# Boundary zeros of the decay buffer for a selective scan that covers four state rows per instruction, within a fused bidirectional Mamba and MoE kernel

A Trainium2 kernel in raw Bass, reviewed for correctness before it was run.

## The reference

~~~python
import numpy as np
import jax
import jax.numpy as jnp
def _softmax(x, axis=-1):
    return jax.nn.softmax(x, axis=axis)
def _gelu(x):
    return jax.nn.gelu(x, approximate=True)
def _silu(x):
    return jax.nn.silu(x)
def _sigmoid(x):
    return jax.nn.sigmoid(x)
def _layernorm(x, axis=-1, eps=1e-05):
    m = jnp.mean(x, axis=axis, keepdims=True)
    v = jnp.var(x, axis=axis, keepdims=True)
    return (x - m) / jnp.sqrt(v + eps)
def _scatter_add(tgt, idx, src, axis=0):
    return tgt.at[idx].add(src)
def _segment_sum(src, seg, n):
    return jax.ops.segment_sum(src, seg, n)
kernel_name = 'mk_prb_d1_jaxref_r8_3e673c'
def setup_inputs(seed: int=0):
    np.random.seed(seed)
    _w = jnp.asarray
    def _L0_attn_setup():
        import jax, jax.numpy as jnp
        from jax import lax
        import numpy as np
        D_MODEL, D_STATE, D_CONV, EXPAND = (128, 16, 4, 2)
        D_INNER = EXPAND * D_MODEL
        DT_RANK = (D_MODEL + 15) // 16
        B, L = (2, 256)
        def layernorm(x, g, b, eps=1e-05):
            mu = jnp.mean(x, -1, keepdims=True)
            var = jnp.mean((x - mu) ** 2, -1, keepdims=True)
            return (x - mu) * lax.rsqrt(var + eps) * g + b
        def mamba(x, in_w, conv_w, conv_b, x_w, dt_w, dt_b, A_log, Dp, out_w):
            Bb, Ll, _ = x.shape
            xz = x @ in_w.T
            xi, z = jnp.split(xz, 2, axis=-1)
            xc = jnp.transpose(xi, (0, 2, 1))
            xc = lax.conv_general_dilated(xc, conv_w[:, None, :], (1,), [(D_CONV - 1, 0)], dimension_numbers=('NCH', 'OIH', 'NCH'), feature_group_count=D_INNER)
            xc = xc + conv_b[None, :, None]
            xi = jax.nn.silu(jnp.transpose(xc, (0, 2, 1)))
            dbc = xi @ x_w.T
            dt, Bm, Cm = jnp.split(dbc, [DT_RANK, DT_RANK + D_STATE], axis=-1)
            delta = jax.nn.softplus(dt @ dt_w.T + dt_b)
            A = -jnp.exp(A_log)
            def step(h, inp):
                d_t, B_t, C_t, u_t = inp
                dA = jnp.exp(d_t[..., None] * A)
                h = h * dA + (d_t * u_t)[..., None] * B_t[:, None, :]
                y = jnp.einsum('bdn,bn->bd', h, C_t)
                return (h, y)
            h0 = jnp.zeros((Bb, D_INNER, D_STATE), x.dtype)
            _, ys = lax.scan(step, h0, (jnp.swapaxes(delta, 0, 1), jnp.swapaxes(Bm, 0, 1), jnp.swapaxes(Cm, 0, 1), jnp.swapaxes(xi, 0, 1)))
            y = jnp.swapaxes(ys, 0, 1) + xi * Dp
            y = y * jax.nn.silu(z)
            return y @ out_w.T
        key = jax.random.key(seed)
        ks = jax.random.split(key, 20)
        s = lambda fan: 1.0 / np.sqrt(fan)
        def mamba_params(k):
            kk = jax.random.split(k, 8)
            return dict(in_w=jax.random.normal(kk[0], (2 * D_INNER, D_MODEL)) * s(D_MODEL), conv_w=jax.random.normal(kk[1], (D_INNER, D_CONV)) * s(D_CONV), conv_b=jnp.zeros((D_INNER,)), x_w=jax.random.normal(kk[2], (DT_RANK + 2 * D_STATE, D_INNER)) * s(D_INNER), dt_w=jax.random.normal(kk[3], (D_INNER, DT_RANK)) * s(DT_RANK), dt_b=jax.random.normal(kk[4], (D_INNER,)) * 0.1, A_log=jnp.log(jnp.arange(1, D_STATE + 1, dtype=jnp.float32))[None, :] * jnp.ones((D_INNER, 1)), D=jnp.ones((D_INNER,)), out_w=jax.random.normal(kk[5], (D_MODEL, D_INNER)) * s(D_INNER))
        f = mamba_params(ks[1])
        b = mamba_params(ks[2])
        inp = {'x': jax.random.normal(ks[0], (B, L, D_MODEL)), 'ln_g': jnp.ones((D_MODEL,)), 'ln_b': jnp.zeros((D_MODEL,)), 'combine_w': jax.random.normal(ks[3], (D_MODEL, 2 * D_MODEL)) * s(2 * D_MODEL), 'combine_b': jnp.zeros((D_MODEL,))}
        for name, p in (('f', f), ('b', b)):
            for k2, v in p.items():
                inp[f'{name}_{k2}'] = v
        return inp
    _L0_attn_in = _L0_attn_setup()
    def _L0_ffn_setup():
        import jax, jax.numpy as jnp
        import numpy as np
        S, B, H, I, E = (64, 2, 128, 352, 8)
        key = jax.random.key(seed)
        ks = jax.random.split(key, 5)
        return {'hidden_states': jax.random.normal(ks[0], (S, B, H), dtype=jnp.float32), 'router_w': jax.random.normal(ks[1], (E, H), dtype=jnp.float32) * 0.02, 'gate_w': jax.random.normal(ks[2], (E, I, H), dtype=jnp.float32) * 0.02, 'up_w': jax.random.normal(ks[3], (E, I, H), dtype=jnp.float32) * 0.02, 'down_w': jax.random.normal(ks[4], (E, H, I), dtype=jnp.float32) * 0.02}
    _L0_ffn_in = _L0_ffn_setup()
    _d = {'L0_attn_x': _L0_attn_in['x'], 'L0_attn_ln_g': _L0_attn_in['ln_g'], 'L0_attn_ln_b': _L0_attn_in['ln_b'], 'L0_attn_combine_w': _L0_attn_in['combine_w'], 'L0_attn_combine_b': _L0_attn_in['combine_b'], 'L0_attn_f_in_w': _L0_attn_in['f_in_w'], 'L0_attn_f_conv_w': _L0_attn_in['f_conv_w'], 'L0_attn_f_conv_b': _L0_attn_in['f_conv_b'], 'L0_attn_f_x_w': _L0_attn_in['f_x_w'], 'L0_attn_f_dt_w': _L0_attn_in['f_dt_w'], 'L0_attn_f_dt_b': _L0_attn_in['f_dt_b'], 'L0_attn_f_A_log': _L0_attn_in['f_A_log'], 'L0_attn_f_D': _L0_attn_in['f_D'], 'L0_attn_f_out_w': _L0_attn_in['f_out_w'], 'L0_attn_b_in_w': _L0_attn_in['b_in_w'], 'L0_attn_b_conv_w': _L0_attn_in['b_conv_w'], 'L0_attn_b_conv_b': _L0_attn_in['b_conv_b'], 'L0_attn_b_x_w': _L0_attn_in['b_x_w'], 'L0_attn_b_dt_w': _L0_attn_in['b_dt_w'], 'L0_attn_b_dt_b': _L0_attn_in['b_dt_b'], 'L0_attn_b_A_log': _L0_attn_in['b_A_log'], 'L0_attn_b_D': _L0_attn_in['b_D'], 'L0_attn_b_out_w': _L0_attn_in['b_out_w'], 'L0_ffn_router_w': _L0_ffn_in['router_w'], 'L0_ffn_gate_w': _L0_ffn_in['gate_w'], 'L0_ffn_up_w': _L0_ffn_in['up_w'], 'L0_ffn_down_w': _L0_ffn_in['down_w']}
    _x0 = _d['L0_attn_x']
    _d['L0_attn_x'] = jax.random.normal(jax.random.fold_in(jax.random.key(seed), 1), (8, 512, 128), dtype=_x0.dtype)
    del _x0
    return _d
def reference(L0_attn_x, L0_attn_ln_g, L0_attn_ln_b, L0_attn_combine_w, L0_attn_combine_b, L0_attn_f_in_w, L0_attn_f_conv_w, L0_attn_f_conv_b, L0_attn_f_x_w, L0_attn_f_dt_w, L0_attn_f_dt_b, L0_attn_f_A_log, L0_attn_f_D, L0_attn_f_out_w, L0_attn_b_in_w, L0_attn_b_conv_w, L0_attn_b_conv_b, L0_attn_b_x_w, L0_attn_b_dt_w, L0_attn_b_dt_b, L0_attn_b_A_log, L0_attn_b_D, L0_attn_b_out_w, L0_ffn_router_w, L0_ffn_gate_w, L0_ffn_up_w, L0_ffn_down_w):
    def _L0_attn_ref(x, ln_g, ln_b, combine_w, combine_b, f_in_w, f_conv_w, f_conv_b, f_x_w, f_dt_w, f_dt_b, f_A_log, f_D, f_out_w, b_in_w, b_conv_w, b_conv_b, b_x_w, b_dt_w, b_dt_b, b_A_log, b_D, b_out_w):
        import jax, jax.numpy as jnp
        from jax import lax
        import numpy as np
        D_MODEL, D_STATE, D_CONV, EXPAND = (128, 16, 4, 2)
        D_INNER = EXPAND * D_MODEL
        DT_RANK = (D_MODEL + 15) // 16
        B, L = (2, 256)
        def layernorm(x, g, b, eps=1e-05):
            mu = jnp.mean(x, -1, keepdims=True)
            var = jnp.mean((x - mu) ** 2, -1, keepdims=True)
            return (x - mu) * lax.rsqrt(var + eps) * g + b
        def mamba(x, in_w, conv_w, conv_b, x_w, dt_w, dt_b, A_log, Dp, out_w):
            Bb, Ll, _ = x.shape
            xz = x @ in_w.T
            xi, z = jnp.split(xz, 2, axis=-1)
            xc = jnp.transpose(xi, (0, 2, 1))
            xc = lax.conv_general_dilated(xc, conv_w[:, None, :], (1,), [(D_CONV - 1, 0)], dimension_numbers=('NCH', 'OIH', 'NCH'), feature_group_count=D_INNER)
            xc = xc + conv_b[None, :, None]
            xi = jax.nn.silu(jnp.transpose(xc, (0, 2, 1)))
            dbc = xi @ x_w.T
            dt, Bm, Cm = jnp.split(dbc, [DT_RANK, DT_RANK + D_STATE], axis=-1)
            delta = jax.nn.softplus(dt @ dt_w.T + dt_b)
            A = -jnp.exp(A_log)
            def step(h, inp):
                d_t, B_t, C_t, u_t = inp
                dA = jnp.exp(d_t[..., None] * A)
                h = h * dA + (d_t * u_t)[..., None] * B_t[:, None, :]
                y = jnp.einsum('bdn,bn->bd', h, C_t)
                return (h, y)
            h0 = jnp.zeros((Bb, D_INNER, D_STATE), x.dtype)
            _, ys = lax.scan(step, h0, (jnp.swapaxes(delta, 0, 1), jnp.swapaxes(Bm, 0, 1), jnp.swapaxes(Cm, 0, 1), jnp.swapaxes(xi, 0, 1)))
            y = jnp.swapaxes(ys, 0, 1) + xi * Dp
            y = y * jax.nn.silu(z)
            return y @ out_w.T
        residual = x
        xn = layernorm(x, ln_g, ln_b)
        out_f = mamba(xn, f_in_w, f_conv_w, f_conv_b, f_x_w, f_dt_w, f_dt_b, f_A_log, f_D, f_out_w)
        out_b = mamba(xn[:, ::-1], b_in_w, b_conv_w, b_conv_b, b_x_w, b_dt_w, b_dt_b, b_A_log, b_D, b_out_w)[:, ::-1]
        out = jnp.concatenate([out_f, out_b], axis=-1) @ combine_w.T + combine_b
        return out + residual
    def _L0_ffn_ref(hidden_states, router_w, gate_w, up_w, down_w):
        import jax, jax.numpy as jnp
        import numpy as np
        S, B, H, I, E = (64, 2, 128, 352, 8)
        router_logits = jnp.einsum('sbh,eh->sbe', hidden_states, router_w)
        routing_indices = jnp.argmax(router_logits, axis=-1)
        out = jnp.zeros_like(hidden_states)
        for e in range(E):
            mask = (routing_indices == e)[..., None]
            xe = jnp.where(mask, hidden_states, 0.0)
            g = jnp.einsum('sbh,ih->sbi', xe, gate_w[e])
            u = jnp.einsum('sbh,ih->sbi', xe, up_w[e])
            ye = jnp.einsum('sbi,hi->sbh', jax.nn.silu(g) * u, down_w[e])
            out = out + jnp.where(mask, ye, 0.0)
        return out
    x = L0_attn_x
    xn = _layernorm(x, axis=-1)
    x = x + _L0_attn_ref(xn, L0_attn_ln_g, L0_attn_ln_b, L0_attn_combine_w, L0_attn_combine_b, L0_attn_f_in_w, L0_attn_f_conv_w, L0_attn_f_conv_b, L0_attn_f_x_w, L0_attn_f_dt_w, L0_attn_f_dt_b, L0_attn_f_A_log, L0_attn_f_D, L0_attn_f_out_w, L0_attn_b_in_w, L0_attn_b_conv_w, L0_attn_b_conv_b, L0_attn_b_x_w, L0_attn_b_dt_w, L0_attn_b_dt_b, L0_attn_b_A_log, L0_attn_b_D, L0_attn_b_out_w) + _L0_ffn_ref(xn, L0_ffn_router_w, L0_ffn_gate_w, L0_ffn_up_w, L0_ffn_down_w)
    return x
_drawn_inputs = setup_inputs
def setup_inputs(seed=0):
    import zlib
    import numpy as np
    out = dict(_drawn_inputs(seed))
    spreads = {'L0_attn_ln_g': (1.0, 0.2),
     'L0_attn_ln_b': (0.0, 0.367),
     'L0_attn_combine_b': (0.0, 0.596),
     'L0_attn_f_conv_b': (0.0, 0.7),
     'L0_attn_f_D': (1.0, 0.573),
     'L0_attn_b_conv_b': (0.0, 0.688),
     'L0_attn_b_D': (1.0, 0.6)}
    factors = {'L0_attn_f_dt_b': 13.412,
     'L0_attn_b_dt_b': 13.769,
     'L0_ffn_router_w': 8.0,
     'L0_ffn_gate_w': 8.0,
     'L0_ffn_up_w': 8.0,
     'L0_ffn_down_w': 8.0,
     'L0_attn_f_A_log': 6.144,
     'L0_attn_b_A_log': 4.557}
    for name, (base, spread) in spreads.items():
        noise = np.random.default_rng([zlib.crc32(name.encode()), seed]).standard_normal(out[name].shape)
        drawn = base * np.exp(spread * noise) if base else spread * noise
        out[name] = jnp.asarray(drawn.astype(out[name].dtype))
    for name, factor in factors.items():
        out[name] = (out[name] * factor).astype(out[name].dtype)
    return out
~~~

## The kernel before

This version read memory that it had not written, or went out of bounds:

~~~text
RuntimeError: Attempt to read data for sbuf tensor dA (id: 35) accessed memory that's partially uninitialized
~~~

Parts that the change does not touch are left out, as marked.

~~~python
import concourse.bass as bass
from concourse import mybir
from contextlib import ExitStack
F32 = mybir.dt.float32
I32 = mybir.dt.int32
U32 = mybir.dt.uint32
ALU = mybir.AluOpType
ACT = mybir.ActivationFunctionType
AX_X = mybir.AxisListType.X
P = 128
NB, L, H = 8, 512, 128
KB = L // P
NBLK = NB * KB
DI, DS, DR, NTAP = 256, 16, 8, 4
NDBC = DR + 2 * DS
G, DD = 4, 32
R = DS // G
J = DI // DD
RH = 2
NSTEP = J * R // RH
UNITS = 2 * NB
E, IF, IFP = 8, 352, 384
NCH = IFP // P
NTILE = NBLK + E - 1
EPS = 1e-5
LAST = UNITS * NSTEP
NP = 3
NA, NH = 3, 8
LEAD = 4
LATE = 2
NW = 3
C_ON_DVE = (LAST - 5, LAST - 3, LAST - 1)
C_ID, C_TRI, C_SEL, C_IOTA, C_THR, C_NOTFIRST, C_TILE = 0, 128, 256, 288, 296, 328, 584
C_SPREAD = C_TILE + NTILE
C_END = C_SPREAD + 4 * P
NCOL = 14
# ... lines 37 to 65 left out
STEPS = max(LAST + 4, late_step(NB - 1) + 1, out_step(NB - 1, 5) + 1, gather_step(NB - 1) + 9)
# ... lines 67 to 72 left out
def mamba_moe_kernel(nc, x, in_wT, conv_wT, x_wT, dt_wT, A_log, out_w, comb_wT, comb_b,
                     col_vectors, router_wT, gate_up, down, consts, out):
    ctx = ExitStack()
    with ctx:
        def sb(name, shape, dt=F32):
            return ctx.enter_context(nc.sbuf_tensor(name, shape, dt))
        def sem(name):
            return ctx.enter_context(nc.semaphore(name))
        def sems(name, n):
            return [sem(f"{name}{i}") for i in range(n)]
        def dram(name, shape, dt=F32):
            return nc.dram_tensor(name, shape, dt, kind="Internal").ap()
# ... lines 85 to 120 left out
        C_rep = sb("C_rep", [P, 2, R, L])
        dA = sb("dA", [P, NA, R * L + 1])
        hs = sb("hs", [P, NH, RH * L])
        yg = sb("yg", [P, 2, 2, L])
        base_in = sb("base_in", [P, KB, H])
# ... lines 126 to 139 left out
        def bank(name):
            return ctx.enter_context(nc.psum_tensor(name, [P, 512], F32))
        Y, F, DU, M = bank("y"), bank("front"), bank("du_spread"), bank("moe")
        in_b = ctx.enter_context(nc.psum_tensor("in_b", [P, R * L], F32))
# ... lines 144 to 182 left out
        act_first, act_thf, act_xsT, act_ys = sem("act_first"), sem("act_thf"), sem("act_xsT"), sem("act_ys")
        dve_const, dve_win, dve_diag, dve_wout = sem("dve_const"), sem("dve_win"), sem("dve_diag"), sem("dve_wout")
        dve_norm, dve_shift = sem("dve_norm"), sem("dve_shift")
        dve_delta, dve_du = sem("dve_delta"), sem("dve_du")
# ... lines 187 to 191 left out
        N_PREFIX = 6
        N_POS, N_TILE_EXPERT = 19, 22
# ... lines 194 to 341 left out
        def tensor_program(e):
# ... lines 343 to 429 left out
            def sum_states(u, p, rh):
                m = NSTEP * u + 4 * p
                wait_c(e, m + 2 + rh)
                for r in range(RH):
                    for w in range(2):
                        c = (2 * p + w) % 4
                        i = e.matmul(Y[c * DD:(c + 1) * DD, :], sel, hs[:, (m + 2 * w + rh) % NH, r * L:(r + 1) * L],
                                     start=False, stop=(rh == 1 and r == RH - 1), skip_group_check=True)
                if rh:
                    i.then_inc(pe_y, 1)
            def bias_mm(b):
# ... lines 441 to 444 left out
                if b == 0:
                    e.wait_ge(dve_const, 1)
                e.matmul(F[:, :].rearrange("p (k h) -> p k h", k=KB), ones[0:1, :],
                         comb_bias[:, :].unsqueeze(1).broadcast_to([1, KB, H]),
# ... lines 449 to 550 left out
        def scalar_program(e):
# ... lines 552 to 582 left out
            def turned_x(b):
                e.wait_ge(pe_x_turned, b + 1)
                if b == 0:
                    e.wait_ge(dve_const, 4)
                    e.wait_ge(in_front, 64)
                if b >= 2:
# ... lines 589 to 621 left out
            def decay(m):
# ... lines 623 to 627 left out
                if m == 0:
                    e.wait_ge(act_A, 2)
                    e.wait_ge(dve_const, 5)
                if m >= 2 * NA and m % 2 == 0:
                    e.wait_ge(dve_scan, m - 2 * NA + 2)
                src = delta_rep[:, q % NP, jj, 1:L] if d == 0 else delta_rep[:, q % NP, jj, 0:L - 1]
                for r in range(RH * rh, RH * rh + RH):
                    i = e.activation(dA[:, m // 2 % NA, r * L + 1:(r + 1) * L], src, ACT.Exp,
                                     scale=A_sb[:, d, 2 * p + jj, r:r + 1])
                i.then_inc(act_decay, 1)
            e.wait_ge(in_rest, 112)
            e.activation(A_sb[:, :, :, :], A_sb[:, :, :, :], ACT.Exp).then_inc(act_A, 1)
            e.wait_ge(act_A, 1)
            e.mul(A_sb[:, :, :, :], A_sb[:, :, :, :], -1.0).then_inc(act_A, 1)
            norm_two(0)
            turned_x(0)
            xi_act(0, 0)
            xi_act(0, 1)
            z_act(0, 0)
            z_act(0, 1)
            dbc_out(0)
            dt_out(0, 0)
            dt_out(0, 1)
            softplus(0)
            for j in range(2):
                e.wait_ge(pe_first, j + 1)
                e.copy(delta_rep[:, 0, j, :], (F, M)[j][:, :]).then_inc(act_first, 1)
            for m in range(LEAD):
                decay(m)
            for m in range(STEPS):
                for n in tiles_at(m, 10, 1):
                    if n:
                        e.wait_ge(pe_down, n)
                        if n >= 3:
                            e.wait_ge(out_ys[(n - 1) % 2], 16 * ((n - 1) // 2))
                        e.copy(ys[:, (n - 1) % 2, :], M[:, IFP:IFP + H]).then_inc(act_ys, 1)
                if m == F0 + 6:
                    e.wait_ge(pe_xs, 1)
                    e.copy(xsT[:, 0, :], M[:, IFP:IFP + P]).then_inc(act_xsT, 1)
                for n in tiles_at(m, 9):
                    e.wait_ge(pe_gate, n + 1)
                    e.wait_ge(pe_xs, min(n + 2, NTILE))
                    if n >= 2:
                        e.wait_ge(dve_acted, n - 1)
                    e.activation(th_f[:, n % 2, :], M[:, 0:IFP], ACT.Silu).then_inc(act_thf, 1)
                    if n + 1 < NTILE:
                        if n >= 1:
                            e.wait_ge(pe_up, n)
                        e.copy(xsT[:, (n + 1) % 2, :], M[:, IFP:IFP + P]).then_inc(act_xsT, 1)
                if m + LEAD < LAST:
                    decay(m + LEAD)
                for c in norms(m, 2):
                    norm_one(c)
                for c in norms(m, 3):
                    turned_xn(c)
                for c in norms(m, 4):
                    keep_logits(c)
                for v in fronts(m, -13):
                    xi_act(v, 0)
                for v in fronts(m, -12):
                    xi_act(v, 1)
                    z_act(v, 0)
                    z_act(v, 1)
                for v in fronts(m, -10):
                    dbc_out(v)
                for v in fronts(m, -9):
                    dt_out(v, 0)
                for v in fronts(m, -8):
                    dt_out(v, 1)
                    softplus(v)
                for b in turns(m, -19):
                    norm_two(b)
                for b in turns(m, -17):
                    turned_x(b)
        def vector_program(e):
            def moments_of(c):
                e.wait_ge(in_x[c % 2], 16 * (c // 2 + 1))
                for k in range(KB):
                    o = e.bn_stats(stats[:, k, :], xin[:, c % 2, k, :])
                o.then_inc(dve_norm, 1)
                e.wait_ge(dve_norm, 4 * c + 1)
                for k in range(KB):
                    o = e.bn_aggr(moments[:, c, k, :], stats[:, k, :])
                o.then_inc(dve_norm, 1)
                e.wait_ge(dve_norm, 4 * c + 2)
                e.tensor_scalar(rstd[:, c, 0, :], moments[:, c, :, 1], EPS, None, ALU.add).then_inc(dve_norm, 1)
                e.wait_ge(dve_norm, 4 * c + 3)
                e.scalar_tensor_tensor(rstd[:, c, 1, :], rstd[:, c, 0, :], EPS, moments[:, c, :, 1],
                                       ALU.mult, ALU.add).then_inc(dve_norm, 1)
            def shifts(c):
                e.wait_ge(pool_rstd, c + 1)
                e.scalar_tensor_tensor(shift[:, c, :, :], rstd[:, c, :, :], -1.0,
                                       moments[:, c, :, 0].unsqueeze(1).broadcast_to([P, 2, KB]),
                                       ALU.mult, ALU.mult).then_inc(dve_shift, 1)
            def du_B(m):
                u, s = divmod(m, NSTEP)
                e.wait_ge(pe_du, J * u + s // 2 + 1)
                if s == 0:
                    e.wait_ge(in_bc[u % 2], 32 * (u // 2 + 1))
                if m:
                    e.wait_ge(dve_scan, m)
                e.tensor_tensor(
                    in_b[:, :].rearrange("p (r t) -> p r t", r=R),
                    DU[:, :].unsqueeze(1).broadcast_to([P, R, L]),
                    B_rep[:, u % 2, :, :], ALU.mult).then_inc(dve_mult, 2)
            def scan(m, first, n):
                d = (m // NSTEP) % 2
                if m >= NH:
                    e.wait_ge(pe_y, (m + 1 - NH) // 4 + 1)
                if m == 0:
                    e.wait_ge(dve_wout, 1)
                e.wait_ge(act_decay, m + 2)
                e.wait_ge(dve_mult, m + 2)
                to = hs[:, m % NH:m % NH + 2, :].rearrange("p a c -> p (a c)")[:, first:first + n]
                a, b = dA[:, m // 2 % NA, :], in_b[:, first:first + n]
                done = n // (RH * L)
                if d == 0:
                    e.tensor_tensor_scan(to, a[:, first:first + n], b, 0.0, ALU.mult, ALU.add).then_inc(dve_scan, done)
                else:
                    e.tensor_tensor_scan(to[:, ::-1], a[:, first + 1:first + n + 1][:, ::-1], b[:, ::-1], 0.0,
                                         ALU.mult, ALU.add).then_inc(dve_scan, done)
            def times_C(m):
                u, s = divmod(m, NSTEP)
                p, rh, jj = place(s)
                e.wait_ge(dve_scan, m + 1)
                e.tensor_tensor(hs[:, m % NH, :], hs[:, m % NH, :],
                                C_rep[:, u % 2, RH * rh:RH * rh + RH, :].rearrange("p r t -> p (r t)"),
                                ALU.mult).then_inc(dve_C, 1)
            def gate(u, h):
                e.wait_ge(pe_y, 4 * u + 2 * h + 2)
                if u >= 2:
                    e.wait_ge(pe_out, 4 * (u // 2))
                e.tensor_tensor(yg[:, u % 2, h, :], Y[:, :], zs[:, u % 2, h, :], ALU.mult).then_inc(dve_gated, 1)
            def out_add(b):
                e.wait_ge(pe_out, 4 * b + 4)
                if b >= NB - LATE:
                    e.wait_ge(dve_late, b - (NB - LATE) + 1)
                else:
                    e.wait_ge(in_base, 16 * (b + 1))
                e.tensor_tensor(base_in[:, :, :].rearrange("p k h -> p (k h)"), F[:, :],
                                base_in[:, :, :].rearrange("p k h -> p (k h)"), ALU.add).then_inc(dve_sum, 1)
            def route():
                one, val, pref, cnt, cum, tmp = (scratch(i) for i in range(6))
                ke, ek = "p (k e) -> p k e", "p (e k) -> p e k"
                iota = cst[:, C_IOTA:C_IOTA + E].unsqueeze(1).broadcast_to([P, NBLK, E])
                best, low = small[:, 0:32], small[:, 32:64]
                e.wait_ge(act_logits, NB)
                e.tensor_reduce(best, logits[:, :, :], AX_X, ALU.max).then_inc(dve_route, 1)
                e.wait_ge(dve_route, 1)
                e.tensor_tensor(val.rearrange(ke, e=E), logits[:, :, :],
                                best.unsqueeze(2).broadcast_to([P, NBLK, E]), ALU.is_ge).then_inc(dve_route, 1)
                e.wait_ge(dve_route, 2)
                e.scalar_tensor_tensor(val.rearrange(ke, e=E), val.rearrange(ke, e=E), -float(E), iota,
                                       ALU.mult, ALU.add).then_inc(dve_route, 1)
                e.wait_ge(dve_route, 3)
                e.tensor_reduce(low, val.rearrange(ke, e=E), AX_X, ALU.min).then_inc(dve_route, 1)
                e.wait_ge(dve_route, 4)
                e.tensor_tensor(one.rearrange("p (e k) -> p k e", e=E), val.rearrange(ke, e=E),
                                low.unsqueeze(2).broadcast_to([P, NBLK, E]), ALU.is_equal).then_inc(dve_route, 1)
                e.wait_ge(pe_route, 1)
                e.tensor_copy(cnt, M[:, 256:512]).then_inc(dve_route, 1)
                e.tensor_copy(pref, M[:, 0:256]).then_inc(dve_route, 1)
                e.wait_ge(dve_route, 7)
                e.tensor_tensor_scan(cum, cst[:, C_NOTFIRST:C_NOTFIRST + 256], cnt, 0.0,
                                     ALU.mult, ALU.add).then_inc(dve_route, 1)
                e.wait_ge(dve_route, 8)
                e.tensor_tensor(pref, pref, cum, ALU.add).then_inc(dve_route, 1)
                e.wait_ge(dve_route, 9)
                e.tensor_tensor(pref, pref, cnt, ALU.subtract).then_inc(dve_route, 1)
                e.wait_ge(dve_route, 10)
                total = cum.rearrange(ek, e=E)[:, :, NBLK - 1:NBLK].broadcast_to([P, E, NBLK])
                thr = cst[:, C_THR:C_THR + NBLK].unsqueeze(1).broadcast_to([P, E, NBLK])
                e.tensor_tensor(tmp.rearrange(ek, e=E), total, thr, ALU.is_gt).then_inc(dve_route, 1)
                e.wait_ge(dve_route, 11)
                ntile, end, first = small[:, 0:E], small[:, E:2 * E], small[:, 2 * E:3 * E]
                e.tensor_reduce(ntile, tmp.rearrange(ek, e=E), AX_X, ALU.add).then_inc(dve_route, 1)
                e.wait_ge(dve_route, 12)
                e.tensor_tensor_scan(end, ones[:, 0:E], ntile, 0.0, ALU.mult, ALU.add).then_inc(dve_route, 1)
                e.wait_ge(dve_route, 13)
                e.tensor_tensor(first, end, ntile, ALU.subtract).then_inc(dve_route, 1)
                e.wait_ge(dve_route, 14)
                e.scalar_tensor_tensor(
                    pref.rearrange(ek, e=E), first.unsqueeze(2).broadcast_to([P, E, NBLK]), float(P),
                    pref.rearrange(ek, e=E), ALU.mult, ALU.add).then_inc(dve_route, 1)
                e.wait_ge(dve_route, 15)
                e.tensor_tensor(pref, pref, one, ALU.mult).then_inc(dve_route, 1)
                e.wait_ge(dve_route, 16)
                e.tensor_reduce(low, pref.rearrange("p (e k) -> p k e", e=E), AX_X, ALU.add).then_inc(dve_route, 1)
                e.wait_ge(dve_route, 17)
                e.tensor_copy(pos_u[:, :], low).then_inc(dve_route, 2)
                te = scratch(6, NTILE * E)
                e.tensor_tensor(
                    te.rearrange("p (n e) -> p n e", e=E), end.unsqueeze(1).broadcast_to([P, NTILE, E]),
                    cst[:, C_TILE:C_TILE + NTILE].unsqueeze(2).broadcast_to([P, NTILE, E]),
                    ALU.is_le).then_inc(dve_route, 1)
                e.wait_ge(dve_route, 20)
                e.tensor_reduce(tmp[:, 0:NTILE], te.rearrange("p (n e) -> p n e", e=E), AX_X,
                                ALU.add).then_inc(dve_route, 1)
                e.wait_ge(dve_route, 21)
                e.tensor_scalar(ej_i[:, :], tmp[:, 0:NTILE], float(E - 1), None, ALU.min).then_inc(dve_route, 1)
            e.memset(ones[:, :], 1.0).then_inc(dve_const, 1)
            e.memset(neg_half[:, :], -0.5).then_inc(dve_const, 1)
            e.memset(xpad[:, :, 0:NTAP - 1], 0.0).then_inc(dve_const, 1)
            e.memset(xpad[:, :, L + NTAP - 1:], 0.0).then_inc(dve_const, 1)
            e.memset(dA[:, :, 0:RH * L + 1:L], 0.0).then_inc(dve_const, 1)
            moments_of(0)
            e.wait_ge(in_front, 64)
            for d in range(2):
                e.tensor_tensor(w_in[:, d, 0:NTAP, :],
                                inw_t[:, d, 0:DI].unsqueeze(1).broadcast_to([P, NTAP, DI]),
                                cwb[:, d, :, :], ALU.mult).then_inc(dve_win, 1)
                e.tensor_copy(w_in[:, d, NTAP, :], inw_t[:, d, DI:2 * DI]).then_inc(dve_win, 1)
                if d == 0:
                    shifts(0)
            for d in range(2):
                for h in range(2):
                    e.tensor_scalar(diag_D[:, d, h, :], ident, cols[:, 8 + 2 * d + h:9 + 2 * d + h], None,
                                    ALU.mult).then_inc(dve_diag, 1)
            e.wait_ge(pe_wout, 1)
            e.tensor_copy(w_out[:, :, :, :].rearrange("p d h o -> p (d h o)"), M[:, :]).then_inc(dve_wout, 1)
            for h in range(2):
                e.wait_ge(act_log, h + 1)
                e.tensor_tensor(tmpA[:, h, :], tmpA[:, h, :], tmpB[:, h, :], ALU.add).then_inc(dve_delta, 1)
                e.wait_ge(dve_delta, h + 1)
                e.wait_ge(act_xi, h + 1)
                e.tensor_tensor(du[:, 0, h, :], tmpA[:, h, :], xi[:, 0, h, :], ALU.mult).then_inc(dve_du, 1)
            for m in range(STEPS):
                u, s = divmod(m, NSTEP)
                for c in norms(m, 1):
                    if c:
                        moments_of(c)
                for c in norms(m, 2):
                    if c:
                        shifts(c)
                for b in range(NB - LATE, NB):
                    if late_step(b) == m:
                        e.wait_ge(in_gather[b % 2], 64 * (b // 2 + 1))
                        e.wait_ge(in_base, 16 * (b + 1))
                        e.tensor_tensor(base_in[:, :, :], base_in[:, :, :], fin[b % 2][:, :, :],
                                        ALU.add).then_inc(dve_late, 1)
                for b in range(NB):
                    if out_step(b, 5) == m:
                        out_add(b)
                if m == R0:
                    route()
                for n in tiles_at(m, 11):
                    e.wait_ge(act_thf, n + 1)
                    e.wait_ge(pe_up, n + 1)
                    if n == 0:
                        e.wait_ge(out_clear, 160)
                    else:
                        e.wait_ge(act_ys, n)
                    if n >= 2:
                        e.wait_ge(pe_down, n - 1)
                    e.tensor_tensor(act_f[:, n % 2, :], th_f[:, n % 2, :], M[:, 0:IFP], ALU.mult).then_inc(dve_acted, 1)
                if s == 11 and u < UNITS:
                    gate(u, 0)
                if s == 3 and 1 <= u <= UNITS:
                    gate(u - 1, 1)
                if m < LAST and m % 2 == 0:
                    du_B(m)
                elif m < LAST - 1:
                    scan(m - 1, 0, R * L)
                elif m == LAST - 1:
                    halves = (0, RH * L) if (LAST // NSTEP - 1) % 2 == 0 else (RH * L, 0)
                    for first in halves:
                        scan(m - 1, first, RH * L)
                for x in C_ON_DVE:
                    if m % 2 and x in (m - 1, m):
                        times_C(x)
        def gpsimd_program(e):
            def inverse_root(c):
                e.wait_ge(dve_norm, 4 * c + 4)
                if c == 0:
                    e.wait_ge(dve_const, 2)
                r = rstd[:, c, :, :].rearrange("p i k -> p (i k)")
                e.tensor_tensor(r, r, neg_half[:, :], ALU.pow).then_inc(pool_rstd, 1)
            def add_base(c):
                e.wait_ge(act_xn, c + 1)
                if c == 0:
                    e.wait_ge(act_xn2, 1)
                e.tensor_tensor(xin[:, c % 2, :, :], xin[:, c % 2, :, :], xn[:, :, :], ALU.add).then_inc(pool_base, 1)
            inverse_root(0)
            e.memset(act_f[:, :, :], 0.0).then_inc(pool_zero, 1)
            for m in range(STEPS):
                u, s = divmod(m, NSTEP)
                for c in norms(m, 1):
                    if c:
                        inverse_root(c)
                for c in norms(m, 2):
                    add_base(c)
                for v in fronts(m, -7):
                    for h in range(2):
                        e.wait_ge(act_log, 2 * v + h + 1)
                        e.tensor_tensor(tmpA[:, h, :], tmpA[:, h, :], tmpB[:, h, :], ALU.add).then_inc(pool_delta, 1)
                        e.wait_ge(pool_delta, 2 * (v - 1) + h + 1)
                        e.wait_ge(act_xi, 2 * v + h + 1)
                        if v >= 2:
                            e.wait_ge(pe_du, J * (v - 1))
                        e.tensor_tensor(du[:, v % 2, h, :], tmpA[:, h, :], xi[:, v % 2, h, :],
                                        ALU.mult).then_inc(pool_du, 1)
                for c in range(NB):
                    for k in range(KB):
                        if R0 + 3 + 2 * c + k // 2 == m:
                            if k == 0:
                                e.wait_ge(in_sort[c % 2], 16 * (c // 2 + 1))
                            if c == 0 and k == 0:
                                e.wait_ge(dve_route, N_POS)
                                e.wait_ge(out_clear, 160)
                            e.indirect_dma_start(
                                out=sorted_d, out_offset=bass.IndirectOffsetOnAxis(
                                    ap=pos_u[:, c * KB + k:c * KB + k + 1], axis=0),
                                in_=attn_in[:, c % 2, k, :], in_offset=None).then_inc(out_sort[c % 2], 16)
                for b in gathers(m, 8):
                    if b < NB - LATE:
                        e.wait_ge(in_attn[b % 2], 16 * (b // 2 + 1))
                        e.wait_ge(in_gather[b % 2], 64 * (b // 2 + 1))
                        e.tensor_tensor(fin[b % 2][:, :, :], fin[b % 2][:, :, :], attn_in[:, b % 2, :, :],
                                        ALU.add).then_inc(pool_fin, 1)
                for b in gathers(m, 0):
                    if b == 0:
                        e.wait_ge(out_ys[0], 16 * (NTILE + 1) // 2)
                        e.wait_ge(out_ys[1], 16 * (NTILE // 2))
                    if b == 1:
                        e.wait_ge(out_xn, 16 * NB)
                        e.wait_ge(pool_base, NB)
                        e.wait_ge(pe_xn_turned, NB)
                    if b in (2, 3, 4, 5, 6, 7):
                        e.wait_ge(out_fin[b % 2], 16 * (b // 2))
                    for k in range(KB):
                        e.indirect_dma_start(
                            out=fin[b % 2][:, k, :], out_offset=None, in_=ffn_d,
                            in_offset=bass.IndirectOffsetOnAxis(
                                ap=pos_u[:, b * KB + k:b * KB + k + 1], axis=0)).then_inc(in_gather[b % 2], 16)
                if m < LAST and m not in C_ON_DVE:
                    p, rh, jj = place(s)
                    e.wait_ge(dve_scan, m + 1)
                    if s == 0:
                        e.wait_ge(in_bc[u % 2], 32 * (u // 2 + 1))
                    e.tensor_tensor(hs[:, m % NH, :], hs[:, m % NH, :],
                                    C_rep[:, u % 2, RH * rh:RH * rh + RH, :].rearrange("p r t -> p (r t)"),
                                    ALU.mult).then_inc(pool_C, 1)
        block = ctx.enter_context(nc.Block())
        block.sync(sync_program)
        block.tensor(tensor_program)
        block.scalar(scalar_program)
        block.vector(vector_program)
        block.gpsimd(gpsimd_program)
def shape_constants():
    import numpy as np
    c = np.zeros((P, C_END), np.float32)
    c[:, C_ID:C_ID + P] = np.eye(P)
    c[:, C_TRI:C_TRI + P] = np.triu(np.ones((P, P)), 1)
    c[:, C_SEL:C_SEL + DD] = np.repeat(np.eye(DD), G, axis=0)
    c[:, C_IOTA:C_IOTA + E] = np.arange(E)
    c[:, C_THR:C_THR + NBLK] = P * np.arange(NBLK)
    c[:, C_NOTFIRST:C_NOTFIRST + E * NBLK] = np.tile(np.arange(NBLK) > 0, E)
    c[:, C_TILE:C_TILE + NTILE] = np.arange(NTILE)
    c[:, C_SPREAD:C_SPREAD + 4 * P] = np.repeat(np.eye(P), G, axis=1)
    return c
def kernel(**inputs):
    import numpy as np
    import concourse.bacc as bacc
    from concourse.bass_utils import run_bass_kernel_spmd
    a = {k: np.asarray(v) for k, v in inputs.items()}
    def both(name, lay):
        return np.ascontiguousarray(np.stack([lay(a[f"L0_attn_{d}_{name}"]) for d in "fb"]))
    def halves(v):
        return v.reshape(2, P).T
    gate_up = np.zeros((E, P, 2, IFP), np.float32)
    gate_up[:, :, 0, :IF] = a["L0_ffn_gate_w"].transpose(0, 2, 1)
    gate_up[:, :, 1, :IF] = a["L0_ffn_up_w"].transpose(0, 2, 1)
    down = np.zeros((E, IFP, H), np.float32)
    down[:, :IF] = a["L0_ffn_down_w"].transpose(0, 2, 1)
    arrays = {
        "x": a["L0_attn_x"].reshape(NBLK * P, H),
        "in_wT": both("in_w", lambda w: w.T).transpose(1, 0, 2),
        "conv_wT": both("conv_w", lambda w: w.T).reshape(2 * NTAP * DI),
        "x_wT": both("x_w", lambda w: w.T.reshape(2, P, NDBC).transpose(1, 0, 2)).transpose(1, 0, 2, 3),
        "dt_wT": both("dt_w", lambda w: w.T).transpose(1, 0, 2),
        "A_log": both("A_log", lambda w: w.reshape(J, DD, G, R).transpose(1, 2, 0, 3).reshape(P, J, R))
        .transpose(1, 0, 2, 3),
        "out_w": both("out_w", lambda w: w).transpose(1, 0, 2),
        "comb_wT": a["L0_attn_combine_w"].T.reshape(2, P, H).transpose(1, 0, 2),
        "comb_b": a["L0_attn_combine_b"].reshape(1, H),
        "col_vectors": np.concatenate(
            [both(n, halves).transpose(1, 0, 2).reshape(P, 4) for n in ("conv_b", "dt_b", "D")]
            + [a["L0_attn_ln_g"].reshape(P, 1), a["L0_attn_ln_b"].reshape(P, 1)], axis=1),
        "router_wT": a["L0_ffn_router_w"].T,
        "gate_up": gate_up.reshape(E, P, 2 * IFP),
        "down": down.reshape(E, NCH, P, H).transpose(0, 2, 1, 3).reshape(E, P, NCH * H),
        "consts": shape_constants(),
    }
    nc = bacc.Bacc("TRN2", target_bir_lowering=False, num_devices=1)
    fed, args = {}, []
    for name, v in arrays.items():
        v = np.ascontiguousarray(v)
        fed["in_" + name] = v
        args.append(nc.dram_tensor("in_" + name, v.shape, mybir.dt.from_np(v.dtype), kind="ExternalInput").ap())
    out = nc.dram_tensor("out_0", (NBLK * P, H), F32, kind="ExternalOutput").ap()
    mamba_moe_kernel(nc, *args, out)
    r = run_bass_kernel_spmd(nc, [fed], core_ids=[0])
    return r.results[0]["out_0"].reshape(NB, L, H)
~~~

## The change

The vector engine runs the state recurrence of a channel tile as one scan over all `R` state rows laid end to end, so `dA` holds `R * L + 1` columns per slot. A zero decay at each row boundary restarts the recurrence: columns 0, L, 2L and so on serve as the first time step going forward and as the last going backward. The memset before the main loop now lays these zeros across the full width of the buffer. The exponentials from the scalar engine fill every column between them.

~~~diff
--- before.py
+++ after.py
@@ -828,9 +828,9 @@
             e.memset(ones[:, :], 1.0).then_inc(dve_const, 1)
             e.memset(neg_half[:, :], -0.5).then_inc(dve_const, 1)
             e.memset(xpad[:, :, 0:NTAP - 1], 0.0).then_inc(dve_const, 1)
             e.memset(xpad[:, :, L + NTAP - 1:], 0.0).then_inc(dve_const, 1)
-            e.memset(dA[:, :, 0:RH * L + 1:L], 0.0).then_inc(dve_const, 1)
+            e.memset(dA[:, :, 0:R * L + 1:L], 0.0).then_inc(dve_const, 1)
             moments_of(0)
             e.wait_ge(in_front, 64)
             for d in range(2):
                 e.tensor_tensor(w_in[:, d, 0:NTAP, :],
~~~

## The check

The check is the build for the chip, then a run in the instruction-level simulator with its race detector on. The run must end, and the outputs must be finite and agree with the reference within bounds. The ways it can end:

A. it passes
B. a data race: two accesses to the same memory (SBUF, PSUM or DRAM) that nothing orders, a PSUM bank conflict among them
C. a semaphore race: a wait that different increments can meet, or an increment or clear that is not ordered with a wait and can change what the wait sees
D. deadlock or hang: instructions wait on each other for ever, whether the build finds the cycle, the simulator stops, or the run times out
E. NaN or inf turns up in an output or on the way
F. wrong values: finite, but they differ from the reference by more than the check allows
G. a read of memory that was never written or still holds another tile's data, or an access out of bounds
H. the build refuses the kernel: no space, an operand or instruction that the hardware rules do not allow, or a check of the builder such as low-precision accumulation
I. the chip stops the program with an error

## The review, before the run

**`dA` coverage.** `decay` writes `r * L + 1:(r + 1) * L`, which is 511 columns for each of the four rows. That leaves columns 0, 512, 1024, 1536 and 2048. The new slice `0:R * L + 1:L` names exactly these five in all `NA` slots, and 2048 is the last column of a 2049-wide slot. A forward scan reads 0..2047 and a backward scan reads 2048..1. Both are now fully written, and each row restarts on a zero.

**Order of the zeros.** `decay(0)` waits for `dve_const` 5, and the scan waits for `act_decay`. The memset is therefore ordered before the scan through the scalar engine.

**`dA` reuse.** `decay(m)` overwrites the slot of scan m-6 and waits for `dve_scan >= m - 4`. Scan m-6 adds 2 and leaves exactly m-4. Safe.

**`in_b`.** It takes four PSUM banks and Y, F, DU and M take four more, eight in all. `du_B(m)` waits for `dve_scan >= m` and adds 2 to `dve_mult`. The scan waits for `dve_mult >= m + 2`. One buffer, correctly serialised.

**`hs` reuse.** The scan of m writes slots of steps m-8 and m-7. It waits for `pe_y >= (m - 7) // 4 + 1`, the group that holds step m-7. Safe.

**Gates.** At s = 11 the gate needs steps 0..7 of the unit, and scans through step 9 have been issued. At s = 3 of the next unit, every step of the previous one has been scanned. No cycle is visible.

**`dve_scan` as a step count.** The Pool multiply of step m waits for `dve_scan >= m + 1` and takes that to mean `hs[:, m % NH, :]` is ready. A full scan adds 2 after writing both slots, so any threshold is sound for it. After scan 252 the count is 254.

**The last pair is different.** At m = 255 the scan of 254 is split in two, and each half adds 1. The order is `halves = (0, RH * L) if (LAST // NSTEP - 1) % 2 == 0 else (RH * L, 0)`. With `LAST` = 256 and `NSTEP` = 16 the test is 15 % 2 = 1, so the order is (1024, 0).

- The first instruction has `first` = 1024. It writes the second half of `to`, which is `hs[:, 7, :]`, step 255. It raises `dve_scan` to 255.
- The second has `first` = 0. It writes `hs[:, 6, :]`, step 254, and raises the count to 256.

Step 254 is not in `C_ON_DVE` = (251, 253, 255), so Pool handles it. Its wait is `e.wait_ge(dve_scan, m + 1)` = 255, which the wrong half satisfies. Pool then multiplies `hs[:, 6, :]` in place by `C_rep` while the vector engine is still scanning into it.

Nothing else orders the two. The second scan does not wait for Pool, and nothing before Pool's multiply waits for that scan. The Trainium skill's architecture page says engines run in parallel and synchronise only through semaphores, so program position gives no help.

Slot 6 holds initialised data from step 246, so the uninitialised-read check stays silent. The race detector should see a write against a read and write of the same bytes. Without it, the wrong products would reach Y.

The reversed order is not needed for the backward direction. The zeros at columns 1024 and 2048 make the halves independent, so (0, 1024) would fit the count. `times_C(255)` waits for 256 and is safe.

**Least trust:** the split final scan and Pool's wait for step 254. The old failure came at the first scan, so the previous run never reached this place.

**Not visible:** the bodies of `place` and `wait_c`, and the PE waits on DU. The indexing in `sum_states` fixes rh as slot parity, which agrees with the reading above.

A 7%, B 79%, C 2%, D 3%, E 1%, F 4%, G 2%, H 1%, I 1%

Forecast: B

## The result

The version failed with a data race.

~~~text
RaceCondition: Single-core race (core 0)
READ(hs) without proper synchronization with prior op WRITE(hs) which is DVE instruction #464, but this READ is only synchronized with DVE instructions through #463.
Prior Instruction I-7477 : DVE TensorScalarPtr wait:S[dve_mult]>=256 out=[dt.float32@hs_set+7167:[[8192, 128], [-1, 1024]]] in=[dt.float32@dA_set+3073:[[6147, 128], [-1, 1024]], 0, dt.float32@in_b_set+1023:[[2048, 128], [-1, 1024]]] op0=AluOpType.mult reverse0=False op1=AluOpType.add reverse1=False apply_transpose=False is_tensor_scalar_addr=False is_scalar_tensor_tensor=True is_tensor_tensor_scan=True negate_second_output=False  update:S[dve_scan]++1
Current Instruction I-8456 :  PL TensorTensor wait:S[dve_scan]>=255 out=[dt.float32@hs_set+6144:[[8192, 128], [1, 1024]]] in=[dt.float32@hs_set+6144:[[8192, 128], [1, 1024]], dt.float32@C_rep_set+2048:[[4096, 128], [1, 1024]]] op=AluOpType.mult  update:S[pool_C]++1
~~~

## The repair

A later version passed the same check. Against the failing version:

~~~diff
--- before.py
+++ after.py
@@ -883,20 +883,19 @@
                 if s == 11 and u < UNITS:
                     gate(u, 0)
                 if s == 3 and 1 <= u <= UNITS:
                     gate(u - 1, 1)
                 if m < LAST and m % 2 == 0:
                     du_B(m)
                 elif m < LAST - 1:
                     scan(m - 1, 0, R * L)
                 elif m == LAST - 1:
-                    halves = (0, RH * L) if (LAST // NSTEP - 1) % 2 == 0 else (RH * L, 0)
-                    for first in halves:
+                    for first in (0, RH * L):
                         scan(m - 1, first, RH * L)
                 for x in C_ON_DVE:
                     if m % 2 and x in (m - 1, m):
                         times_C(x)
         def gpsimd_program(e):
             def inverse_root(c):
                 e.wait_ge(dve_norm, 4 * c + 4)
                 if c == 0:
                     e.wait_ge(dve_const, 2)
~~~

## Why

The fault is in the last pair of scan steps, on the vector engine. It lies in lines the change did not touch.

`dve_scan` is used as a step count. Pool's multiply of step m waits with `e.wait_ge(dve_scan, m + 1)` and then works in place on `hs[:, m % NH, :]`. A full scan of 2048 columns has `done = n // (RH * L)` = 2. It raises the count by 2 only after both slots of its pair are written, so the count cannot run ahead of either slot. The full scans of steps 0, 2, ..., 252 are 127 instructions and bring the count to 254.

At m = 255 the scan of step 254 is split into two instructions of 1024 columns, each adding 1. Their order comes from `halves = (0, RH * L) if (LAST // NSTEP - 1) % 2 == 0 else (RH * L, 0)`. With `LAST` = 256 and `NSTEP` = 16, the test value is 15 % 2 = 1, so the order is (1024, 0). The first instruction writes slot 7, step 255, and raises the count to 255. The second writes slot 6, step 254, and raises it to 256. Step 254 is not in `C_ON_DVE`, which holds 251, 253 and 255, so Pool multiplies it. Pool's wait for 255 is met by the half that wrote the other slot.

The message matches this number by number.
- The prior write has `out` at offset 7167 with step -1. That is 6 * 1024 + 1023, the last column of slot 6.
- Its `dA` offset 3073 is 2049 + 1024. Slot `254 // 2 % 3` = 1 starts at 2049, and the backward read with `first` = 0 starts at column 1024. It waits for `dve_mult` 256 and adds 1.
- Pool's instruction reads and writes `hs` from 6144, which is slot 6, after `dve_scan` 255.
- "Only synchronized with DVE instructions through #463" is the slot 7 half; #464 is the slot 6 half.

The repair replaces the conditional order by `for first in (0, RH * L):`. Slot 6 is then written first and carries the count to 255; slot 7 follows and carries it to 256. Pool's wait for 255 now means step 254. `times_C(255)` waits for 256 and gets step 255. This is a cure, because the semaphore value now stands for the data it guards.

The new order does not harm the backward recurrence. Each half is its own instruction with initial value 0.0. Reversed, the halves start on columns 1024 and 2048, both zeroed by the memset. The later version passed, which agrees.

The memset line, `0:R * L + 1:L`, has no part in the race. Before it, columns 1536 and 2048 of each `dA` slot were unwritten, and the first scan already read column 1536. With it the uninitialised read is gone, and the run got as far as the last pair of steps.

Making Pool wait for 256 at step 254 would also order the two accesses, but that is not run. The run does not show what values the race would have produced, since the detector stopped it.

## On a chip

Yes, it could: Pool may read slot 6 before the backward scan has filled it, or the scan may overwrite Pool's products, and the wrong numbers would go through `sum_states` into Y with no error. This rests on the code and on the architecture page of the Trainium skill, which says engines run in parallel, ordered only by semaphores, and calls unsynchronised access to the same memory a real hazard; no chip run is shown.

## The review in hindsight

The review found the fault and chose the right letter. The deciding step was to ask which slot each increment of `dve_scan` stands for, instead of only comparing totals. It evaluated `(LAST // NSTEP - 1) % 2` with real numbers, got the order (1024, 0), and saw that count 255 comes from `hs[:, 7, :]` while Pool's wait for 255 guards `hs[:, 6, :]`. It also checked `C_ON_DVE` to be sure that step 254 belongs to Pool. The slot, the wait value and both instructions appear in the tool's message.

It also saw that the reversed order is not needed, since columns 1024 and 2048 are zero, and named the order that the repair uses.

One small overstatement: "Without it, the wrong products would reach Y" should say could, since that depends on timing which no run shows.

## What to carry to other kernels

When one instruction that signals for several buffers is split, check which buffer each partial increment covers, because a total that still adds up can stand for the wrong one. Work out the order of the pieces with the actual constants, above all where it depends on direction or parity. When a change clears an early failure, read on to the end of the loop: special last trips may not have been reached by any earlier run.
